# A change to a kernel

A Trainium2 kernel in Tile for eight cores. Each change is traced through the code before it is run; then its result is given, and at the end why.

## The inputs

From the reference program:

~~~python
kernel_name = 'mk_perceiver_d1_seqx_r8_e53472'
~~~

The reference program's inputs, by name, type and shape, before any split over the cores:

~~~text
x: bfloat16 [32, 64, 128]
ctx_1024: bfloat16 [32, 1601, 128]
L0_xattn_Wq: bfloat16 [128, 128]
L0_xattn_bq: bfloat16 [128]
L0_xattn_Wk: bfloat16 [128, 128]
L0_xattn_bk: bfloat16 [128]
L0_xattn_Wv: bfloat16 [128, 128]
L0_xattn_bv: bfloat16 [128]
L0_xattn_Wo: bfloat16 [128, 128]
L0_attn_w_qkv: bfloat16 [128, 384]
L0_attn_b_qkv: bfloat16 [384]
L0_attn_a_q: bfloat16 [8, 16]
L0_attn_b_q: bfloat16 [16, 8]
L0_attn_a_v: bfloat16 [8, 16]
L0_attn_b_v: bfloat16 [16, 8]
L0_attn_w_proj: bfloat16 [128, 128]
L0_attn_b_proj: bfloat16 [128]
L0_ffn_gate_w: bfloat16 [8, 128]
L0_ffn_w1: bfloat16 [8, 512, 128]
L0_ffn_w2: bfloat16 [8, 128, 512]
L0_ffn_w3: bfloat16 [8, 512, 128]
~~~

## The kernel

This version passes the check below.

~~~python
import concourse.bass as bass
from concourse import mybir
from concourse.kernels.custom_comms.mesh import tile_mesh_allgather_device
F32 = mybir.dt.float32
BF = mybir.dt.bfloat16
AF = mybir.ActivationFunctionType
ALU = mybir.AluOpType
AX = mybir.AxisListType
B, N, E, H, M = 4, 64, 128, 16, 1601
SCALE = 8 ** -0.5
SHIFT, KAPQ, KAPK = -72.0, 5.75, 9.5
SSHIFT, SKAP = -60.0, 7.0
RDLO, RDHI = 1e-37, 1e32
NF = 6
GROUPS = ((0, 1), (2, 3))
LAST = len(GROUPS) - 1
NACC = 5
NFIRST = 5
SHARD = ("core_a", "core_b", "hbm")
def input_shard_spec():
    return {"x": (SHARD, None, None), "ctx_1024": (SHARD, None, None)}
def bc(ap, axis, n):
    return ap.unsqueeze(axis).broadcast_to([*ap.shape[:axis], n, *ap.shape[axis:]])
class K:
    def __init__(self, tc, ins, outs):
        self.tc, self.nc, self.ins, self.outs = tc, tc.nc, ins, outs
        self.exact = False
        self.tiles = self.npu = 0
        self.starting = 0
    def sb(self, shape, dt, name, tag=None, bufs=None):
        kw = {}
        self.tiles += 1
        if self.exact:
            name, tag = "X" + name, "X" + (tag or name)
        if bufs:
            kw["bufs"] = bufs
        return self.pool.tile(shape, dt, name=name, tag=tag or name, **kw)
    def pkv(self, shape, dt=F32):
        return self.psk.tile(shape, dt, name="pk", tag="pk")
    def pu(self, shape):
        self.npu += 1
        if self.npu % 4 in (1, 2):
            return self.pkv(shape)
        return self.psu.tile(shape, F32, name="pu", tag="pu")
    def pub(self, shape):
        return self.psu.tile(shape, F32, name="pu", tag="pu")
    def pc(self, shape):
        return self.psc.tile(shape, F32, name="pc", tag="pc")
    def pm(self, shape, dt=F32, g=0):
        if not self.in_main:
            return self.psc.tile(shape, dt, name="pc", tag="pc")
        if self.starting:
            self.starting += 1
            if self.starting % 3:
                return self.pss.tile(shape, dt, name="s", tag="s")
        return self.psm.tile(shape, dt, name="pm", tag="pm")
    def load(self):
        nc, ins = self.nc, self.ins
        nc.scalar.preload_act_table_set("exp_and_others")
        self.ctxT = [self.sb([128, M], BF, f"ctxT{b}") for b in range(B)]
        self.xin = self.sb([128, 2, E], BF, "xin")
        self.wnat = self.sb([128, 4, E], BF, "wnat")
        self.rowsA = self.sb([4, E], BF, "rowsA")
        self.rowq = self.sb([1, E], BF, "rowq")
        self.rowsB = self.sb([12, E], BF, "rowsB")
        self.wqkv = self.sb([128, 384], BF, "wqkv")
        self.wproj = self.sb([128, E], BF, "wproj")
        self.bproj = self.sb([1, E], BF, "bproj")
        self.w1T = self.sb([128, 4096], BF, "w1T")
        self.w3T = self.sb([128, 4096], BF, "w3T")
        self.w2T = self.sb([128, 4, 1024], BF, "w2T")
        def ctx(b, lo, hi):
            nc.sync.dma_start_transpose(out=self.ctxT[b][:, lo:hi], in_=ins["ctx_1024"][b][lo:hi, :])
        def wl(q, i, k):
            q.dma_start(out=self.wnat[:, i, :], in_=ins["L0_xattn_" + k][:, :])
        nc.scalar.dma_start(out=self.xin[:], in_=ins["x"].rearrange("(g b) n d -> (b n) g d", b=2))
        ctx(0, 0, 512)
        wl(nc.sync, 1, "Wq")
        wl(nc.scalar, 0, "Wk")
        wl(nc.scalar, 2, "Wv")
        ctx(0, 512, 1600)
        nc.sync.dma_start(out=self.rowsA[:], in_=ins["ctx_1024"][:, 1600, :])
        for b in range(1, B):
            ctx(b, 0, 1600)
        nc.sync.dma_start_transpose(out=self.w1T[:], in_=ins["L0_ffn_w1"].rearrange("e h d -> (e h) d"))
        nc.sync.dma_start_transpose(out=self.w3T[:], in_=ins["L0_ffn_w3"].rearrange("e h d -> (e h) d"))
        nc.sync.dma_start_transpose(out=self.w2T[:], in_=ins["L0_ffn_w2"].rearrange("e d h -> (e d) h"))
        self.consts0()
    def load2(self):
        nc, ins = self.nc, self.ins
        g = nc.gpsimd
        row = lambda n, lo, hi, at: g.dma_start(out=self.rowsB[at : at + (hi - lo) // 128, :], in_=ins[n][lo:hi].rearrange("(o d) -> o d", d=128))
        g.dma_start(out=self.wnat[:, 3, :], in_=ins["L0_xattn_Wo"][:, :])
        row("L0_xattn_bv", 0, 128, 0)
        row("L0_attn_b_qkv", 0, 384, 1)
        g.dma_start(out=self.rowsB[4:12, :], in_=ins["L0_ffn_gate_w"][:, :])
        g.dma_start(out=self.wqkv[:], in_=ins["L0_attn_w_qkv"][:, :])
        g.dma_start(out=self.wproj[:], in_=ins["L0_attn_w_proj"][:, :])
        g.dma_start(out=self.bproj[:], in_=ins["L0_attn_b_proj"].rearrange("(o d) -> o d", o=1))
        self.lora = {}
        for k in ("q", "v"):
            a = self.sb([8, 16], BF, "la" + k)
            b_ = self.sb([16, 8], BF, "lb" + k)
            g.dma_start(out=a[:], in_=ins["L0_attn_a_" + k][:, :])
            g.dma_start(out=b_[:], in_=ins["L0_attn_b_" + k][:, :])
            self.lora[k] = (a, b_)
    def consts0(self):
        g = self.nc.gpsimd
        g.dma_start(out=self.rowq[:], in_=self.ins["L0_xattn_bq"].rearrange("(o d) -> o d", o=1))
        self.half = self.sb([128, 1], F32, "half")
        g.memset(self.half[:], -0.5)
        self.ident = self.sb([128, 128], BF, "ident")
        g.memset(self.ident[:], 0.0)
        g.affine_select(out=self.ident[:], in_=self.ident[:], pattern=[[-1, 128]], base=0, channel_multiplier=1, compare_op=ALU.not_equal, fill=1.0)
        m16 = self.sb([128, 16], BF, "m16")
        g.memset(m16[:], 1.0)
        g.affine_select(out=m16[:], in_=m16[:], pattern=[[-8, 16]], base=0, channel_multiplier=1, compare_op=ALU.is_ge, fill=0.0)
        g.affine_select(out=m16[:], in_=m16[:], pattern=[[8, 16]], base=7, channel_multiplier=-1, compare_op=ALU.is_ge, fill=0.0)
        self.m16 = m16
    def consts1(self):
        v = self.nc.vector
        self.vaug = [self.sb([128, 13, 8, 17], BF, f"vaug{b}") for b in range(B)]
        self.v2aug = [self.sb([128, 8, 17], BF, f"v2aug{b}") for b in range(len(GROUPS))]
        for t in self.vaug:
            v.memset(t[:, :, :, 16:17], 1.0)
        for t, bs in zip(self.v2aug, GROUPS):
            if len(bs) == 2:
                v.memset(t[:, :, 16:17], 1.0)
            else:
                v.memset(t[:], 0.0)
                for i in range(2):
                    v.memset(t[64 * i : 64 * i + 64, 4 * i : 4 * i + 4, 16:17], 1.0)
        self.ones1 = self.sb([128, 1], BF, "ones1")
        v.memset(self.ones1[:], 1.0)
        v.memset(self.res[0][:, E:], 0.0)
        self.ones = self.sb([1, 128], BF, "ones")
        v.memset(self.ones[:], 1.0)
    def masks(self):
        nc = self.nc
        m16 = self.m16
        self.mask8 = self.sb([128, 8, 64], BF, "mask8")
        nc.vector.tensor_tensor(out=self.mask8[:], in0=bc(m16[:, 0:8], 2, 64), in1=bc(m16[:, 8:16], 2, 64), op=ALU.add)
        self.par = self.sb([128, 2], F32, "par")
        nc.vector.tensor_reduce(out=self.par[:], in_=m16[:].rearrange("p (a b) -> p b a", b=2), axis=AX.X, op=ALU.add)
    def prep_w(self, i):
        nc = self.nc
        ps = self.pm([128, E], BF)
        nc.tensor.transpose(ps[:], self.wnat[:, i, :], self.ident[:])
        nc.vector.tensor_copy(self.wT[:, i, :], ps[:])
    def prep_rows(self):
        nc = self.nc
        ps = self.pm([128, 4], BF)
        nc.tensor.transpose(ps[:], self.rowsA[:], self.ident[0:4, 0:4])
        self.colsA = self.sb([128, 4], BF, "colsA")
        nc.vector.tensor_copy(self.colsA[:], ps[:])
    def prep2(self):
        nc = self.nc
        self.prep_w(3)
        yield
        ps = self.pm([128, 12], BF)
        nc.tensor.transpose(ps[:], self.rowsB[:], self.ident[0:12, 0:12])
        self.cols = self.sb([128, 12], BF, "cols")
        nc.vector.tensor_copy(self.cols[:], ps[:])
        self.gateT = self.cols[:, 4:12]
        self.wo2 = self.sb([128, 2, E], BF, "wo2")
        self.wp2 = self.sb([128, 2, E], BF, "wp2")
        for hh in range(2):
            nc.vector.tensor_scalar(out=self.wo2[:, hh, :], in0=self.wT[:, 3, :], scalar1=self.par[:, hh : hh + 1], scalar2=None, op0=ALU.mult)
            nc.vector.tensor_scalar(out=self.wp2[:, hh, :], in0=self.wproj[:], scalar1=self.par[:, hh : hh + 1], scalar2=None, op0=ALU.mult)
        yield
        i8 = self.ident[0:8, 0:8]
        r8 = self.sb([8, 16, 8], BF, "r8")
        nc.vector.tensor_copy(r8[:], bc(i8, 1, 16))
        self.wqv = self.sb([128, 2, E], BF, "wqv")
        self.bqv = self.sb([128, 1], BF, "bqv")
        self.bqrow = self.sb([1, E], BF, "bqrow")
        for i, k in enumerate(("q", "v")):
            a, b_ = self.lora[k]
            bt = self.sb([16, 16, 8], BF, "bt" + k)
            nc.vector.tensor_copy(bt[:], bc(b_[:], 1, 16))
            yield
            ps = self.pm([16, 128])
            nc.tensor.matmul(ps[:], a[:], r8[:].rearrange("p a b -> p (a b)"), start=True, stop=True)
            aT = self.sb([16, 128], BF, "aT" + k)
            nc.vector.tensor_scalar(out=aT[:], in0=ps[:], scalar1=2.0, scalar2=None, op0=ALU.mult)
            yield
            ps2 = self.pm([128, 128])
            nc.tensor.matmul(ps2[:], aT[:], bt[:].rearrange("p a b -> p (a b)"), start=True, stop=True)
            m = self.sb([128, 16, 8], F32, "bdf" + k)
            nc.vector.tensor_tensor(out=m[:], in0=ps2[:].rearrange("p (a b) -> p a b", b=8), in1=bc(self.m16[:], 2, 8), op=ALU.mult)
            mb = self.sb([128, 128], BF, "bdm" + k)
            nc.vector.tensor_add(mb[:], m[:].rearrange("p a b -> p (a b)"), self.ident[:])
            wsl = self.wqkv[:, 0:128] if k == "q" else self.wqkv[:, 256:384]
            yield
            ps3 = self.pm([128, 128], BF)
            nc.tensor.transpose(ps3[:], wsl, self.ident[:])
            wt = self.sb([128, 128], BF, "wt" + k)
            nc.vector.tensor_copy(wt[:], ps3[:])
            yield
            ps4 = self.pm([128, 256])
            nc.tensor.matmul(ps4[:, 0:128], wt[:], mb[:], start=True, stop=True)
            col = self.cols[:, 1 + 2 * i : 2 + 2 * i]
            if k == "q":
                nc.tensor.matmul(ps4[0:1, 128:256], col, mb[:], start=True, stop=True)
                nc.vector.tensor_copy(self.bqrow[:], ps4[0:1, 128:256])
            else:
                nc.tensor.matmul(ps4[:, 128:129], mb[:], col, start=True, stop=True)
                nc.vector.tensor_copy(self.bqv[:], ps4[:, 128:129])
            nc.vector.tensor_copy(self.wqv[:, i, :], ps4[:, 0:128])
            yield
        ps = self.pm([128, 2, E])
        nc.tensor.matmul(ps[:, 0, :], self.cols[:, 0:1].broadcast_to([128, 128]), self.wT[:, 3, :], start=True, stop=True)
        nc.tensor.matmul(ps[:, 1, :], self.bqv[:].broadcast_to([128, 128]), self.wproj[:], start=True, stop=False)
        nc.tensor.matmul(ps[:, 1, :], self.ones[:], self.bproj[:], start=False, stop=True)
        self.crow = self.sb([128, 2, E], F32, "crow")
        nc.vector.tensor_copy(self.crow[:], ps[:])
        xc = self.sb([128, 2, E], F32, "xc")
        nc.gpsimd.tensor_tensor(xc[:], self.xin[:], bc(self.crow[:, 0, :], 1, 2), ALU.add)
        self.xc = [xc[:, g, :] for g in range(2)]
        yield
    def layernorm(self, x, tag, g=0):
        nc = self.nc
        nt = x.shape[0]
        tag = f"{tag}{nt}"
        st = self.sb([nt, 6], F32, "st" + tag, bufs=2)
        mv = self.sb([nt, 2], F32, "mv" + tag, bufs=2)
        nc.vector.bn_stats(st[:], x)
        nc.vector.bn_aggr(mv[:], st[:])
        ve = self.sb([nt, 1], F32, "ve" + tag, bufs=2)
        nc.vector.tensor_scalar(out=ve[:], in0=mv[:, 1:2], scalar1=1e-5, scalar2=None, op0=ALU.add)
        rs = self.sb([nt, 1], F32, "rs" + tag, bufs=2)
        if tag[0] == "b" and g == 0 and not self.exact:
            self.hold = self.last_bd.ins
        nc.gpsimd.tensor_tensor(rs[:], ve[:], self.half[:nt], ALU.pow)
        yield
        if tag[0] != "a" or g:
            yield
        if tag[0] == "a" and g:
            yield
        xn = self.sb([nt, E], BF, "xn" + tag, bufs=2)
        nc.vector.tensor_scalar(out=xn[:], in0=x, scalar1=mv[:, 0:1], scalar2=rs[:, 0:1], op0=ALU.subtract, op1=ALU.mult)
        yield
        ps = self.pm([128, nt], BF, g)
        nc.tensor.transpose(ps[:], xn[:], self.ident[:nt, :nt])
        t = self.sb([128, nt], BF, "tp" + tag, bufs=2)
        nc.vector.tensor_copy(t[:], ps[:])
        self.xnat = xn
        yield
        return t
    def qproj(self, w, row, xnT, ps):
        self.nc.tensor.matmul(ps, row, self.ones[:, : xnT.shape[1]], start=True, stop=False, skip_group_check=True)
        self.nc.tensor.matmul(ps, w, xnT, start=False, stop=True, skip_group_check=True)
    def clamp(self, out, x, kap):
        self.nc.vector.tensor_scalar(out=out, in0=x, scalar1=kap, scalar2=-kap, op0=ALU.min, op1=ALU.max)
    def blockdiag(self, q, tag, eng):
        bd = self.sb([128, 8, 64], BF, tag, bufs=2)
        self.last_bd = eng.tensor_tensor(out=bd[:], in0=bc(q, 1, 8), in1=self.mask8[:], op=ALU.mult)
        return bd
    def q_pair(self, g):
        nc = self.nc
        xnT = yield from self.layernorm(self.xin[:, g, :], "a", g)
        ps = self.pm([128, 128])
        self.qproj(self.wT[:, 1, :], self.rowq[:], xnT[:], ps[:])
        qc = self.sb([128, 128], BF, "qca", bufs=2)
        self.clamp(qc[:], ps[:], KAPQ)
        self.chk_q.append(qc)
        if g:
            yield
        for bp in range(2):
            self.bds[2 * g + bp] = self.blockdiag(qc[:, 64 * bp : 64 * bp + 64], f"bda{bp}", nc.gpsimd if g or bp else nc.vector)
    def kmat(self, b, c0):
        lo, hi = c0 * 128, min(M, c0 * 128 + 512)
        ps = self.pkv([128, 512])
        self.nc.tensor.matmul(ps[:, : hi - lo], self.wT[:, 0, :], self.ctxT[b][:, lo:hi], start=True, stop=True)
        return ps
    def kevac(self, b, c0, ps):
        lo, hi = c0 * 128, min(M, c0 * 128 + 512)
        if b not in self.kt:
            self.kt[b] = self.sb([128, M], BF, f"kt{b}")
        src = ps[:, : hi - lo]
        if self.starting:
            raw = self.sb([128, 512], BF, "kraw")
            self.nc.scalar.copy(raw[:], src)
            src = raw[:]
        self.clamp(self.kt[b][:, lo:hi], src, KAPK)
    def kv(self, b):
        nc = self.nc
        for c0 in range(0, 13, 4):
            lo, hi = c0 * 128, min(M, c0 * 128 + 512)
            if c0 == 8:
                nc.vector.tensor_copy(self.ctxT[b][:, 1600:1601], self.colsA[:, b : b + 1])
            if b + c0 > 0:
                self.kevac(b, c0, self.kmat(b, c0))
                yield
            ps = self.pkv([128, 4, 8, 16])
            nch = min(4, 13 - c0)
            for j in range(nch):
                k0, k1 = (c0 + j) * 128, min(M, (c0 + j) * 128 + 128)
                nc.tensor.matmul(ps[: k1 - k0, j].rearrange("p a b -> p (a b)"), self.ctxT[b][:, k0:k1], self.wT[:, 2, :], start=True, stop=True)
            kp = 128 if nch == 4 else 65
            nc.vector.tensor_copy(self.vaug[b][:kp, c0 : c0 + nch, :, 0:16], ps[:kp, :nch])
            yield
    def scores(self, b, c):
        nc = self.nc
        k0, k1 = c * 128, min(M, c * 128 + 128)
        kp = k1 - k0
        bdf = self.bds[b][:].rearrange("p a n -> p (a n)")
        s = self.pss.tile([128, 1024], F32, name="s", tag="s")
        for i in range(2):
            nc.tensor.matmul(s[:kp, i * 512 : i * 512 + 512], self.kt[b][64 * i : 64 * i + 64, k0:k1], bdf[64 * i : 64 * i + 64, :], start=True, stop=True)
        return s, kp, (b, c)
    def exp(self, s, kp, _):
        p = self.sb([128, 1024], BF, "p", bufs=6)
        self.nc.scalar.activation(p[:kp, :], s[:kp, :], AF.Exp, scale=SCALE, bias=SHIFT)
        return p
    def av(self, b, c, kp, p):
        if c == 0:
            pool, tag = (self.psy, "py") if self.exact else (self.pso, "po")
            self.po[b] = pool.tile([128, 8, 48], F32, name=tag, tag=tag)
        po = self.po[b]
        v = self.vaug[b][:kp, c].rearrange("p a b -> p (a b)")
        for hp in range(8):
            n = min(48, 136 - 17 * hp)
            self.nc.tensor.matmul(po[:, hp, 0:n], p[:kp, hp * 128 : hp * 128 + 128], v[:, 17 * hp : 17 * hp + n], start=(c == 0 and hp == 0), stop=(c == 12 and hp == 7), skip_group_check=True)
    def normalise1(self, po, tag, at):
        nc = self.nc
        rd = self.chk_rd[:, at]
        nc.vector.reciprocal(rd, po[:, :, 16])
        on = self.sb([128, 8, 16], BF, "on" + tag, bufs=2)
        nc.vector.tensor_tensor(out=on[:], in0=po[:, :, 0:16], in1=bc(rd, 2, 16), op=ALU.mult)
        return on
    def absmax(self, out, x):
        self.nc.vector.tensor_reduce(out=out, in_=x, axis=AX.X, op=ALU.max, apply_absolute_value=True)
    def flag(self, i, x, op, limit):
        junk = self.sb([128, 64], BF, "junk", bufs=2)
        self.nc.vector.tensor_scalar(out=junk[:, : x.shape[1]], in0=x, scalar1=limit, scalar2=0.0, op0=op, op1=ALU.max, accum_out=self.res[0][:, E + i : E + i + 1])
    def checks_main(self):
        self.chk_k = self.sb([128, 16], F32, "chk_k")
        for j in range(16):
            b, lo = j // 4, j % 4 * 512
            self.absmax(self.chk_k[:, j : j + 1], self.kt[b][:, lo : min(M, lo + 512)])
            yield
    def checks_tail(self):
        cq = self.sb([128, 2], F32, "cq")
        for i, qc in enumerate(self.chk_q):
            self.absmax(cq[:, i : i + 1], qc[:])
        for i in range(2):
            self.absmax(self.chk_s[:, i : i + 1], self.self0[i][:])
        self.flag(0, self.chk_k[:], ALU.is_ge, KAPK)
        self.flag(1, cq[:], ALU.is_ge, KAPQ)
        self.flag(2, self.chk_s[:], ALU.is_ge, SKAP)
        rd = self.chk_rd[:].rearrange("p a b -> p (a b)")
        self.flag(3, rd, ALU.is_gt, RDHI)
        self.flag(4, rd, ALU.is_lt, RDLO)
    def normalise2(self, on, tag, g=0):
        nc = self.nc
        if tag[0] == "x":
            ps = self.pkv([128, 128], BF)
        elif tag == "last":
            ps = self.psu.tile([128, 128], BF, name="pu", tag="pu")
        else:
            ps = self.pm([128, 128], BF, g)
        nc.tensor.transpose(ps[:], on[:].rearrange("p a b -> p (a b)"), self.ident[:])
        t = self.sb([128, 128], BF, "ot" + tag, bufs=2)
        nc.vector.tensor_copy(t[:], ps[:])
        return t
    def project(self, ots, w2, g):
        ps = self.pm([64 * len(ots), 128], F32, g)
        for bp in range(len(ots)):
            for hh in range(2):
                self.nc.tensor.matmul(ps[64 * bp : 64 * bp + 64, :], ots[bp][:, hh * 64 : hh * 64 + 64], w2[:, hh, :], start=(hh == 0), stop=(hh == 1))
        return ps
    def self_scores(self, kc, bd, s):
        for i in range(2):
            for bp in range(2):
                self.nc.tensor.matmul(s[i][64 * bp : 64 * bp + 64, :], kc[64 * i : 64 * i + 64, bp * 64 : bp * 64 + 64], bd[bp][64 * i : 64 * i + 64].rearrange("p a n -> p (a n)"), start=True, stop=True)
    def after(self, i, first, why):
        self.tc.add_manual_dep(i.ins, first.ins.name, mybir.DependencyInfo(mybir.DependencyClass.NoSync, mybir.DependencyReason.DATA), reason=why)
        return i
    def self_exp(self, out, s):
        i = self.nc.scalar.activation(out, s, AF.Exp, scale=SCALE, bias=SSHIFT)
        return i if self.in_main else self.after(i, self.last_silu, "exp's table follows the first silus'")
    def tail(self, g):
        nc = self.nc
        bs = GROUPS[g]
        nb = len(bs)
        nt = 64 * nb
        def sb(shape, dt, name):
            return self.sb(shape, dt, f"{name}_{nt}", bufs=2)
        ps = self.project([self.ots[b] for b in bs], self.wo2, g)
        x1 = sb([nt, E], F32, "x1")
        nc.vector.tensor_add(x1[:], ps[:], self.xc[g])
        xnT = yield from self.layernorm(x1[:], "b", g)
        x1c = sb([nt, E], F32, "x1c")
        nc.gpsimd.tensor_tensor(x1c[:], x1[:], self.crow[:nt, 1, :], ALU.add)
        ps = self.pm([128, 3, 128], F32, g)
        psq = self.pm([128, 128], F32, g)[:, :nt] if g == LAST else ps[:, 0, :nt]
        self.qproj(self.wqv[:, 0, :], self.bqrow[:], xnT[:], psq)
        nc.tensor.matmul(ps[:, 1, :nt], self.wqkv[:, 128:256], xnT[:], start=True, stop=True)
        for i in range(2 // nb):
            vc = slice(64 * i, 64 * i + 64) if nb == 1 else slice(0, 128)
            nc.tensor.matmul(ps[64 * i : 64 * i + nt, 2, vc], xnT[:], self.wqv[:, 1, vc], start=True, stop=True)
        qc = sb([128, nt], BF, "qcb")
        if self.exact:
            nc.vector.tensor_copy(qc[:], psq)
        else:
            self.clamp(qc[:], psq, SKAP)
        bd = [] if self.exact else [self.blockdiag(qc[:, bp * 64 : bp * 64 + 64], f"bdb{bp}", nc.vector) for bp in range(nb)]
        kc = sb([128, nt], BF, "kc")
        if self.exact:
            nc.vector.tensor_copy(kc[:], ps[:, 1, :nt])
        else:
            self.clamp(kc[:], ps[:, 1, :nt], SKAP)
        va = self.v2aug[g]
        v = ps[:, 2, :].rearrange("p (a b) -> p a b", b=16)
        if nb == 2:
            nc.vector.tensor_copy(va[:, :, 0:16], v)
        else:
            for i in range(2):
                nc.vector.tensor_copy(va[64 * i : 64 * i + 64, 4 * i : 4 * i + 4, 0:16], v[64 * i : 64 * i + 64, 4 * i : 4 * i + 4])
        yield
        if self.exact:
            p = self.sb([128, 1024], BF, "p", bufs=2)
            for bp in range(nb):
                bdx, mx = self.exact_max(qc[:, bp * 64 : bp * 64 + 64], kc[:, bp * 64 : bp * 64 + 64], 64)
                self.exact_p(p, bdx, mx, kc[:, bp * 64 : bp * 64 + 64], 64 * bp)
        elif self.in_main:
            self.self0 = (qc, kc)
            self.extra = (kc, bd)
            while self.extra is not None:
                yield
            p = self.p2
            yield
        else:
            p = self.sb([128, 1024], BF, "p", bufs=6)
            sc = [self.pm([128, 512], F32, g) for i in range(2)]
            self.self_scores(kc, bd, sc)
            self.at_exp = True
            yield
            for i in range(2):
                self.last_exp = self.self_exp(p[:, 512 * i : 512 * i + 512], sc[i][:])
        ons = []
        for bp in range(nb):
            po = self.pkv([128, 8, 17]) if bp and self.in_main else self.pm([128, 8, 17], F32, g)
            for hp in range(8):
                r, c = (slice(64 * bp, 64 * bp + 64), hp * 128) if nb == 2 else (slice(0, 128), hp % 4 * 128)
                nc.tensor.matmul(po[:, hp, :], p[r, c : c + 128], va[r, hp, :], start=(hp == 0), stop=(hp == 7), skip_group_check=True)
            ons.append(self.normalise1(po, "b", B + bs[bp]))
        yield
        ots = []
        for bp in range(nb):
            ots.append(self.normalise2(ons[bp], "xb" if bp and self.in_main else "b", g))
        yield
        ps = self.project(ots, self.wp2, g)
        x2 = sb([nt, E], F32, "x2")
        nc.vector.tensor_add(x2[:], ps[:], x1c[:])
        xT = yield from self.layernorm(x2[:], "c", g)
        xn = self.xnat
        ps = self.pm([nt, 8], F32, g)
        nc.tensor.matmul(ps[:], xT[:], self.gateT, start=True, stop=True)
        sc = sb([nt, 8], F32, "sc")
        nc.vector.tensor_copy(sc[:], ps[:])
        top = sb([nt, 8], F32, "top")
        nc.vector.max(top[:], sc[:])
        mid = sb([nt, 1], F32, "mid")
        nc.vector.tensor_scalar(out=mid[:], in0=top[:, 0:1], scalar1=top[:, 1:2], scalar2=-0.5, op0=ALU.add, op1=ALU.mult)
        yield
        ex = sb([nt, 8], F32, "ex")
        nc.scalar.activation(ex[:], sc[:], AF.Tanh, bias=mid[:, 0:1])
        em = sb([nt, 8], F32, "em")
        nc.vector.tensor_scalar(out=em[:], in0=sc[:], scalar1=top[:, 1:2], scalar2=0.5, op0=ALU.is_ge, op1=ALU.mult)
        yield
        cw = self.sb([nt, 8], F32, f"cw{g}")
        nc.vector.scalar_tensor_tensor(out=cw[:], in0=ex[:], scalar=1.0, in1=em[:], op0=ALU.add, op1=ALU.mult)
        if g == LAST or self.exact:
            self.moe_in[g] = (x2, xT, cw)
            ne = 8 - NACC
            dg = sb([nt, ne, nt], BF, "dg3")
            nc.gpsimd.tensor_tensor(out=dg[:], in0=bc(self.ident[:nt, :nt], 1, ne), in1=bc(cw[:, NACC:], 2, nt), op=ALU.mult)
            self.xdg = (xn, dg)
            if not self.exact:
                self.absmax(self.chk_s[:, 2:3], qc[:])
                self.absmax(self.chk_s[:, 3:4], kc[:])
                self.checks_tail()
            return
        dg = sb([nt, 8, nt], BF, "dg")
        nc.gpsimd.tensor_tensor(out=dg[:], in0=bc(self.ident[:nt, :nt], 1, 8), in1=bc(cw[:], 2, nt), op=ALU.mult)
        for _ in range(3):
            yield
        xw = self.sb([128, 8, nt], BF, f"xw{g}")
        per = 512 // nt
        for e in range(0, 8, per):
            ps = self.pm([128, 512], F32, g) if self.in_main else self.pu([128, 512])
            nc.tensor.matmul(ps[:], xn[:], dg[:, e : e + per].rearrange("p a b -> p (a b)"), start=True, stop=True)
            dst = xw[:, e : e + per].rearrange("p a b -> p (a b)")
            if self.in_main:
                nc.vector.tensor_copy(dst, ps[:])
            else:
                nc.scalar.copy(dst, ps[:])
            yield
        self.moe_in[g] = (x2, xT, xw)
    def silu(self, out, a):
        self.last_silu = self.nc.scalar.activation(out, a, AF.Silu)
        if self.at_exp and not self.exact:
            self.after(self.last_silu, self.last_exp, "silu's table follows exp's")
    def keep_warm(self, ps, n):
        for _ in range(n):
            self.nc.tensor.matmul(ps[:], self.zeros[:, 0:128], self.zeros[:], start=True, stop=True)
    def up0(self, at):
        x2, xT, xw = self.moe_in[0]
        tl = self.pu([128, 2, 256])
        for k in range(2):
            for j in range(2):
                e, c = divmod(at + j, 4)
                w = (self.w1T, self.w3T)[k][:, e * 512 + c * 128 : e * 512 + c * 128 + 128]
                self.nc.tensor.matmul(tl[:, k, j * 128 : j * 128 + 128], w, xT[:] if k == 0 else xw[:, e, :], start=True, stop=True)
        return tl
    def moe0(self, e0, e1):
        nc = self.nc
        x2, xT, xw = self.moe_in[0]
        if e0 == 0:
            self.py0 = self.psy.tile([128, 128], F32, name="py", tag="py")
        py = self.py0
        for at in range(4 * e0, 4 * e1, 2):
            tl = self.up.pop(at, None) or self.up0(at)
            e = at // 4
            u = self.sb([128, 256], BF, "u256", bufs=4)
            h = self.sb([128, 256], BF, "h256", bufs=6)
            self.silu(u[:], tl[:, 0])
            if at % 4 == 0 or at in (2, 6):
                nc.vector.tensor_tensor(out=h[:], in0=u[:], in1=tl[:, 1], op=ALU.mult)
            else:
                bs = self.sb([128, 256], BF, "bs256", bufs=3)
                nc.scalar.copy(bs[:], tl[:, 1])
                nc.gpsimd.tensor_tensor(out=h[:], in0=u[:], in1=bs[:], op=ALU.mult)
            for j in range(2):
                e, c = divmod(at + j, 4)
                nc.tensor.matmul(py[:], h[:, j * 128 : j * 128 + 128], self.w2T[:, c, e * 128 : e * 128 + 128], start=(at + j == 0), stop=(at + j == 31), skip_group_check=True)
        if e1 == 8:
            nc.vector.tensor_add(self.res[0][:, :E], py[:], x2[:])
    def moe1(self, g=LAST):
        nc = self.nc
        x2, xT, cw = self.moe_in[g]
        self.macc = x2
        hs = {}
        tl = {}
        def up(e, k):
            bank = (self.pkv, self.pc)[k] if e % 3 < 2 else self.pub
            t = tl[e, k] = bank([128, 512])
            for c in range(4):
                nc.tensor.matmul(t[:, c * 128 : c * 128 + 128], (self.w1T, self.w3T)[k][:, e * 512 + c * 128 : e * 512 + c * 128 + 128], xT[:] if k == 0 or e < NACC else self.xwl[:, e - NACC], start=True, stop=True)
        def gate(e):
            u = self.sb([128, 512], BF, "u512", bufs=4)
            h = hs[e] = self.sb([128, 512], BF, "h512", bufs=5)
            n = 256 if e == 7 else 512
            for lo in range(0, 512, n):
                part = slice(lo, lo + n)
                self.silu(u[:, part], tl[e, 0][:, part])
                nc.vector.tensor_tensor(out=h[:, part], in0=u[:, part], in1=tl[e, 1][:, part], op=ALU.mult)
        def down(e):
            h = hs.pop(e)
            acc = self.macc
            if e <= NACC:
                self.mpy = self.psy.tile([128, 128], F32, name="py", tag="py")
            py = self.mpy
            for c in range(4):
                nc.tensor.matmul(py[:], h[:, c * 128 : c * 128 + 128], self.w2T[:, c, e * 128 : e * 128 + 128], start=(c == 0 and e <= NACC), stop=(c == 3 and (e < NACC or e == 7)), skip_group_check=True)
            if e < NACC:
                nacc = self.sb([128, E], F32, "acc", bufs=3)
                yc = self.sb([128, E], F32, "yc", bufs=2)
                nc.scalar.activation(yc[:], py[:], AF.Copy, scale=cw[:, e : e + 1])
                nc.gpsimd.tensor_tensor(nacc[:], yc[:], acc[:], ALU.add)
                self.macc = nacc
            elif e == 7:
                nc.vector.tensor_tensor(out=self.res[g][:, :E], in0=py[:], in1=acc[:], op=ALU.add)
        up(0, 0)
        for e in range(8):
            if e < 7:
                up(e + 1, 0)
            if e == 2:
                xn, dg = self.xdg
                ps = self.psy.tile([128, 128 * (8 - NACC)], F32, name="py", tag="py")
                nc.tensor.matmul(ps[:], xn[:], dg[:].rearrange("p a b -> p (a b)"), start=True, stop=True)
                self.xwl = self.sb([128, 8 - NACC, 128], BF, "xwl")
                nc.vector.tensor_copy(self.xwl[:].rearrange("p a b -> p (a b)"), ps[:])
            up(e, 1)
            gate(e)
            if e >= 3:
                down(e - 3)
        for e in (5, 6, 7):
            down(e)
    def finish_batch(self, b):
        on = self.normalise1(self.po[b], "x", b)
        yield
        yield
        self.ots[b] = self.normalise2(on, "x")
        self.done.add(b)
        yield
    def exact_max(self, q, kT, nk):
        nc = self.nc
        bd = self.sb([128, 16, 64], BF, "bd", bufs=2)
        nc.vector.tensor_tensor(out=bd[:], in0=bc(q, 1, 16), in1=bc(self.m16[:], 2, 64), op=ALU.mult)
        nm = self.sb([128, 8], BF, "nm", bufs=2)
        for hp in range(8):
            np_ = (nk + 511) // 512
            mx = self.sb([128, 4], F32, "mx", bufs=2)
            for i in range(np_):
                w = min(512, nk - 512 * i)
                ps = self.pu([128, 512])
                nc.tensor.matmul(ps[:, :w], bd[:, 2 * hp : 2 * hp + 2].rearrange("p a n -> p (a n)"), kT[:, 512 * i : 512 * i + w], start=True, stop=True)
                nc.vector.tensor_reduce(out=mx[:, i : i + 1], in_=ps[:, :w], axis=AX.X, op=ALU.max)
            m = self.sb([128, 1], F32, "m", bufs=2)
            nc.vector.tensor_reduce(out=m[:], in_=mx[:, :np_], axis=AX.X, op=ALU.max)
            nc.vector.tensor_scalar(out=nm[:, hp : hp + 1], in0=m[:], scalar1=-1.0, scalar2=None, op0=ALU.mult)
        ps = self.pm([8, 128], BF)
        nc.tensor.transpose(ps[:], nm[:], self.ident[:])
        md = self.sb([8, 8, 128], BF, "md", bufs=2)
        nc.vector.tensor_tensor(out=md[:], in0=bc(ps[:], 1, 8), in1=bc(self.ident[0:8, 0:8], 2, 128), op=ALU.mult)
        return bd, md
    def exact_p(self, p, bd, md, kT, at):
        nc = self.nc
        kp = kT.shape[1]
        r = slice(at, at + kp)
        for i in range(2):
            ps = self.pu([128, 512])
            nc.tensor.matmul(ps[r, :], kT, bd[:, 8 * i : 8 * i + 8].rearrange("p a n -> p (a n)"), start=True, stop=False, skip_group_check=True)
            nc.tensor.matmul(ps[r, :], self.ones8[:, :kp], md[:, 4 * i : 4 * i + 4].rearrange("p a n -> p (a n)"), start=False, stop=True, skip_group_check=True)
            nc.scalar.activation(p[r, 512 * i : 512 * i + 512], ps[r, :], AF.Exp, scale=SCALE)
    def run_exact(self):
        nc = self.nc
        self.exact = True
        self.chk_rd = self.sb([128, 2 * B, 8], F32, "chk_rd")
        self.ones8 = self.sb([8, 128], BF, "ones8")
        nc.vector.memset(self.ones8[:], 1.0)
        qcs = []
        for g in range(2):
            it = self.layernorm(self.xin[:, g, :], "a")
            try:
                while True:
                    next(it)
            except StopIteration as e:
                xnT = e.value
            ps = self.pm([128, 128])
            self.qproj(self.wT[:, 1, :], self.rowq[:], xnT[:], ps[:])
            qc = self.sb([128, 128], BF, f"qc{g}")
            nc.vector.tensor_copy(qc[:], ps[:])
            qcs.append(qc)
        for b in range(B):
            kT = self.sb([128, M], BF, "kt", bufs=2)
            for lo in range(0, M, 512):
                hi = min(M, lo + 512)
                ps = self.pm([128, 512])
                nc.tensor.matmul(ps[:, : hi - lo], self.wT[:, 0, :], self.ctxT[b][:, lo:hi], start=True, stop=True)
                nc.vector.tensor_copy(kT[:, lo:hi], ps[:, : hi - lo])
            bd, md = self.exact_max(qcs[b // 2][:, b % 2 * 64 : b % 2 * 64 + 64], kT[:], M)
            for c in range(13):
                k0, k1 = c * 128, min(M, c * 128 + 128)
                p = self.sb([128, 1024], BF, "p", bufs=2)
                self.exact_p(p, bd, md, kT[:, k0:k1], 0)
                self.av(b, c, k1 - k0, p)
            self.ots[b] = self.normalise2(self.normalise1(self.po[b], "x", b), f"e{b}")
        for g in range(len(GROUPS)):
            for _ in self.tail(g):
                pass
            self.moe1(g)
    def run(self):
        tc, nc = self.tc, self.nc
        cores = [list(range(8))]
        with tc.sbuf_pool(name="sb", bufs=1) as self.pool:
            w = [E + NF, E]
            self.res = [self.sb([128, n], BF, f"res{g}") for g, n in enumerate(w)]
            eshape = [[128, 8, E + NF], [128, 8, 2, E]]
            every = [self.sb(n, BF, f"every{g}") for g, n in enumerate(eshape)]
            self.in_main = True
            self.wT = self.sb([128, 4, E], BF, "wT")
            self.kt, self.po, self.ots, self.bds, self.moe_in, self.acc = {}, {}, {}, {}, {}, {}
            self.chk_q = []
            self.chk_s = self.sb([128, 4], F32, "chk_s")
            self.chk_rd = self.sb([128, 2 * B, 8], F32, "chk_rd")
            psk = tc.psum_pool(name="psk", bufs=2)
            self.psk = psk.__enter__()
            with tc.psum_pool(name="pss", bufs=2) as self.pss, tc.psum_pool(name="pso", bufs=1) as self.pso, tc.psum_pool(name="psm", bufs=1) as self.psm:
                with tc.manual_schedule():
                    self.body()
            tc.hold_ready_signals(cores, self.hold)
            out = self.outs[0].rearrange("(r b) n d -> r b n d", b=B)
            def send(g, every):
                bs = GROUPS[g]
                dst = out[:, bs[0] : bs[-1] + 1]
                if g == 0:
                    tile_mesh_allgather_device(tc, every[:], self.res[g][:], "R p f -> S p R f", replica_groups=cores)
                    nc.sync.dma_start(out=dst.rearrange("r b n d -> (b n) r d"), in_=every[:, :, :E])
                else:
                    tile_mesh_allgather_device(tc, every[:64], self.res[g][:], "R (p t) f -> S p R t f", sizes={"t": 2}, replica_groups=cores)
                    nc.sync.dma_start(out=dst.rearrange("r b (m t) d -> (b m) r (t d)", t=2), in_=every[:64].rearrange("p r t f -> p r (t f)"))
            with tc.psum_pool(name="psy", bufs=2, reuse_waits="tile") as self.psy, tc.psum_pool(name="psc", bufs=2, reuse_waits="tile") as self.psc, tc.psum_pool(name="psu", bufs=2, reuse_waits="tile") as self.psu:
                self.end()
                send(0, every[0])
                ps = self.pm([1, 8, NF], F32, LAST)
                nc.tensor.matmul(ps[:], self.ones1[:], every[0][:, :, E:], start=True, stop=True)
                bad = self.sb([1, 1], mybir.dt.int32, "bad")
                nc.vector.tensor_reduce(out=bad[:], in_=ps[:].rearrange("p a b -> p (a b)"), axis=AX.X, op=ALU.max)
                send(1, every[1])
                rv = nc.values_load(bad[0:1, 0:1], min_val=0, max_val=128)
                with tc.If(rv != 0):
                    self.run_exact()
                    for g in range(len(GROUPS)):
                        send(g, self.sb(eshape[g], BF, f"every{g}"))
            psk.__exit__(None, None, None)
    def body(self):
        self.zeros = self.sb([128, 512], BF, "zeros")
        self.nc.vector.memset(self.zeros[:], 0.0)
        self.load()
        self.consts1()
        idle = self.pso.tile([128, 512], F32, name="po", tag="po")
        self.keep_warm(idle, 8)
        self.masks()
        self.starting = 2
        q0 = self.q_pair(0)
        next(q0)
        self.load2()
        next(q0)
        self.prep_w(0)
        kvg = (x for b in range(B) for x in self.kv(b))
        kvn = 1
        kps = self.kmat(0, 0)
        next(q0)
        self.prep_w(1)
        self.kevac(0, 0, kps)
        for _ in q0:
            pass
        self.starting = 0
        self.done = set()
        self.xrun = False
        def fillers():
            self.prep_rows()
            yield
            yield from self.q_pair(1)
            yield from self.prep2()
            while 1 not in self.done:
                yield
            yield from self.tail(0)
        fg = fillers()
        cg, cj = self.checks_main(), 0
        self.extra = self.self0 = None
        chunks = [(b, c) for b in range(B) for c in range(13)]
        self.keep_warm(idle, 5)
        s = self.scores(*chunks[0])
        self.prep_w(2)
        pend = []
        urgent, fresh = None, False
        t = 0
        while s is not None:
            if s[2] is None:
                self.p2 = self.sb([128, 1024], BF, "p", bufs=6)
                self.self_exp(self.p2[:], s[0][:])
            else:
                p = self.exp(*s)
            if s[2] is None:
                self.extra, self.xrun = None, False
            else:
                pend.append((*s[2], s[1], p))
            if self.extra and not self.xrun:
                self.xrun = True
                st = self.pss.tile([128, 1024], F32, name="s", tag="s")
                self.self_scores(*self.extra, (st[:, 0:512], st[:, 512:1024]))
                s = (st, 128, None)
            else:
                t += 1
                s = self.scores(*chunks[t]) if t < len(chunks) else None
            n0 = self.tiles
            if t < len(chunks) - 1 and not (urgent and fin == 0):
                next(fg, None)
            light = t > 45 or self.tiles == n0
            n = 0
            while len(pend) > (2 if t < 4 else 1) and n < 2 and not (fresh and pend[0][1] == 0):
                a = pend.pop(0)
                self.av(*a)
                n += 1
                if a[1] == 12:
                    urgent, fin, fresh = self.finish_batch(a[0]), a[0], True
                    next(urgent)
                    break
            else:
                if urgent:
                    next(urgent)
                    fresh = False
                    if fin in self.done:
                        urgent = None
            kvstep = kvn < min(32, (t + 5) * 8 / 13)
            if kvstep:
                next(kvg)
                kvn += 1
            early = 7 <= t < 12 or 17 <= t < 25
            if (early and (not kvstep or t % 2 == 0) or t > 45 or t >= 28 and light and not kvstep) and not urgent and kvn > min(31, 2 * cj + 1):
                next(cg, None)
                cj += 1
        for _ in fg:
            pass
        self.up = {at: self.up0(at) for at in (0, 2)}
        for a in pend:
            self.av(*a)
        self.on3 = self.normalise1(self.po[3], "x", 3)
        for _ in cg:
            pass
        self.fg = fg
        self.in_main = False
    def end(self):
        self.ots[3] = self.normalise2(self.on3, "last", LAST)
        self.at_exp = False
        chain = self.tail(LAST)
        while not self.at_exp:
            next(chain)
        self.at_exp = False
        for _ in self.fg:
            pass
        self.moe0(0, NFIRST)
        self.at_exp = True
        for _ in chain:
            pass
        self.moe0(NFIRST, 8)
        self.moe1()
def kernel(tc, ins, outs):
    K(tc, ins, outs).run()
~~~

## The check

Each version is built for the chip and then run in the instruction-level simulator with its race detector on. The run must end, and the outputs must be finite and agree with the reference within bounds. A version can fail by a data race, a semaphore race, a deadlock, NaN or inf, wrong values, a read of memory that it has not written, or a refusal by the build. The simulator fills memory that was never written with NaN and refuses most reads of bytes that still belong to an earlier tile. Tile gives a tile its slot at its first write; tiles of one tag take their slots in the order in which the code first writes them, while other ready work may be reordered; a deadlock over slots is found when the kernel is built.

## Change 1, to the kernel above

~~~diff
--- before.py
+++ after.py
@@ -335,11 +335,18 @@
         junk = self.sb([128, 64], BF, "junk", bufs=2)
         self.nc.vector.tensor_scalar(out=junk[:, : x.shape[1]], in0=x, scalar1=limit, scalar2=0.0, op0=op, op1=ALU.max, accum_out=self.res[0][:, E + i : E + i + 1])
     def checks_main(self):
-        self.chk_k = self.sb([128, 16], F32, "chk_k")
+        g = self.nc.gpsimd
+        acc = self.sb([128, 512], BF, "chk_acc")
         for j in range(16):
             b, lo = j // 4, j % 4 * 512
-            self.absmax(self.chk_k[:, j : j + 1], self.kt[b][:, lo : min(M, lo + 512)])
-            yield
+            x = self.kt[b][:, lo : min(M, lo + 512)]
+            a = acc[:, : x.shape[1]]
+            g.tensor_tensor(a, x, a if j else self.zeros[:], ALU.abs_max)
+            yield
+        for n in (256, 128):
+            g.tensor_tensor(acc[:, :n], acc[:, :n], acc[:, n : 2 * n], ALU.abs_max)
+        self.chk_k = self.sb([128, 1], F32, "chk_k")
+        self.absmax(self.chk_k[:], acc[:, :128])
     def checks_tail(self):
         cq = self.sb([128, 2], F32, "cq")
         for i, qc in enumerate(self.chk_q):
@@ -768,10 +775,8 @@
             else:
                 t += 1
                 s = self.scores(*chunks[t]) if t < len(chunks) else None
-            n0 = self.tiles
             if t < len(chunks) - 1 and not (urgent and fin == 0):
                 next(fg, None)
-            light = t > 45 or self.tiles == n0
             n = 0
             while len(pend) > (2 if t < 4 else 1) and n < 2 and not (fresh and pend[0][1] == 0):
                 a = pend.pop(0)
@@ -791,8 +796,7 @@
             if kvstep:
                 next(kvg)
                 kvn += 1
-            early = 7 <= t < 12 or 17 <= t < 25
-            if (early and (not kvstep or t % 2 == 0) or t > 45 or t >= 28 and light and not kvstep) and not urgent and kvn > min(31, 2 * cj + 1):
+            if t >= 14 and kvn > min(31, 2 * cj + 1):
                 next(cg, None)
                 cj += 1
         for _ in fg:
~~~

### Trace

1. The diff has three hunks.
 - `checks_main`: the vector engine's 16 `absmax` reductions into `chk_k[:, j]` become 16 GpSimd `tensor_tensor` calls with `ALU.abs_max` into a new SBUF tile `chk_acc` [128, 512] bf16. Two in-place folds follow, then one vector `absmax` into `chk_k`, now [128, 1].
 - Main loop, first part: `n0` and `light` go.
 - Main loop, second part: `early` goes, and the gate on `next(cg, None)` becomes `t >= 14 and kvn > min(31, 2 * cj + 1)`.
 - No PSUM tile, pool, hand-written semaphore or loop bound is touched.

2. Are any removed names still read? `light` was used only in the removed condition, and `n0` only in `light`. `early` was used only in the same `if`. `self.tiles` is still counted in `sb` and nobody now compares it. `urgent`, `fin`, `fresh` and `kvstep` keep their assignments; `kvstep` still guards `next(kvg)`. No NameError arises.

3. Shapes in the loop.
 - j = 0: b = 0, lo = 0, x = `kt[0][:, 0:512]`, a = `acc[:, :512]`, second input `zeros[:]` [128, 512]. All three are 512 wide.
 - j = 3: lo = 1536, hi = min(1601, 2048) = 1601, x is 65 wide, a = `acc[:, :65]`. They match.
 - j = 4: b = 1, lo = 0, 512 wide again.
 - j = 15: b = 3, lo = 1536, 65 wide.
 - Folds: n = 256 takes `acc[:, :256]` and `acc[:, 256:512]`; n = 128 takes `acc[:, :128]` and `acc[:, 128:256]`.
 Every operand pair agrees and stays inside 512 columns.

4. Is every byte of `acc` written before it is read? The j = 0 call writes all 512 columns and takes `zeros` instead of `acc`, so nothing unwritten enters. `zeros` is a [128, 512] bf16 tile, bufs=1 under its own tag, written by `self.nc.vector.memset(self.zeros[:], 0.0)` at the head of `body`. No other tile takes that tag, so its contents are still zero at t = 14. The 65-wide trips leave columns 65 to 511 holding earlier maxima, which is what a running maximum wants. The folds read only columns written at j = 0 or later.

5. Can `checks_main` read a `kt` chunk whose write has not yet been issued in the code?
 The `kv` generator skips the K half for b = 0, c0 = 0, which was done by `self.kevac(0, 0, kps)`. Its first step is therefore V of chunk 0; step 2 is K of chunk 1, step 3 its V, and in general K of chunk m is step 2m. `kvn` starts at 1 and rises by one per step, so steps done = kvn - 1.
 - cj = 0: the gate needs kvn > 1, and chunk 0 was written before the loop.
 - cj = 5: the gate needs kvn >= 12, hence 11 steps; K of chunk 5 is step 10. Done.
 - cj = 15: min(31, 31) = 31, kvn >= 32, 31 steps; K of chunk 15 is step 30. Done.
 `kevac` creates `self.kt[b]` at the batch's first chunk, so the dictionary lookup succeeds too. Old and new gates share this `kvn` clause. The dropped clauses concern load only: `urgent`, `light` and `early` mention no data that `cg` reads.

6. Does the generator reach its end, so that `chk_k` exists? It has 16 yields; the 17th `next` runs the folds, creates `chk_k` and ends. At cj = 16 the gate is kvn > 31, and kvn does reach 32, since `min(32, (t + 5) * 8 / 13)` is 32 from t = 47. Whatever is left is drained by `for _ in cg: pass` before `in_main` turns false. `next(cg, None)` on an exhausted generator does nothing. `checks_tail` reads `self.chk_k` only from `tail(LAST)` in `end`, after that. In `run_exact` the call is behind `if not self.exact`. The name is always set first.

7. Does `flag(0, self.chk_k[:], ALU.is_ge, KAPK)` accept one column? `junk[:, : x.shape[1]]` becomes `junk[:, :1]`, and `accum_out` still writes `res[0][:, E:E+1]`. With op1 max over one element, the flag is 1 if the value is at least 9.5, else 0. A true maximum over the 16 chunks gives the same answer as sixteen maxima flagged together.

8. Rounding: `kt` is bf16 and clamped to ±9.5, and 9.5 is exact in bf16. Taking absolute values and maxima selects existing bf16 values, so `acc` in bf16 loses nothing. A clamped element yields exactly 9.5 and still trips `is_ge`. If `abs_max` had a weaker meaning than max(|a|, |b|), only the fallback trigger would change; the main outputs do not depend on it when no clamp is hit.

9. Operand legality on GpSimd. All operands are SBUF tiles: `kt`, `zeros`, `acc`. The Trainium skill's PSUM page forbids GpSimd any PSUM operand, and none is present. All start at partition 0 with bf16 elements at even offsets, so they are element-aligned. The positional form (out, in0, in1, op) matches `nc.gpsimd.tensor_tensor(xc[:], self.xin[:], ...)`. Whether `ALU.abs_max` is accepted for a GpSimd `tensor_tensor` is not shown; the Trainium skill does not say. The printed code uses add, mult and pow there. This stays an open risk, kept in the odds.

10. Ordering on the Pool queue. Trip j reads and writes `acc`, which trip j - 1 wrote, on partitions 0 to 127. The GPSIMD page warns that consecutive Pool instructions are not a barrier between Q7 cores when one reads partitions another core wrote. Here each lane reads its own partition, so core k rereads only partitions 16k to 16k+15. The dependence is also a RAW on a Tile tile, which Tile tracks from its access history. The in-place folds have output identical to in0 and disjoint from in1, so there is no partial overlap. The final vector `absmax` reads `acc` across engines; Tile places that wait. The `kt` writes by vector before the Pool reads get the same treatment, and each `kt{b}` has its own tag and is written once per column.

11. Can the new Pool work close a cycle? Inside `manual_schedule` the additions stand in code order, and each waits only on things earlier in that order: `kevac` on vector, the earlier `acc` write, the memset. Later Pool work such as `rs` in `layernorm` or `xc` queues behind them and is delayed, not blocked. `self.hold` is still `last_bd` at tail(0)'s first layernorm, the `q_pair(1)` blockdiag, which waits on none of the new instructions. No slot of a rotating tag is held by the new code: `chk_acc` has one tile under its own tag.

12. Space: `chk_acc` adds 1024 bytes per partition and `chk_k` shrinks from 64 bytes. The large tiles (`ctxT`, `kt`, `vaug` at about 13 to 14 KiB each, the three FFN weights at 8 KiB each, `p` at 12 KiB) are far from 208 KiB, so the growth is small.

13. Weighing: no race, unwritten read, cycle or wrong index turned up. The riskiest new access is GpSimd's read of `kt[b]` chunk j, closed by `kvn > min(31, 2 * cj + 1)` with K of chunk m at step 2m. The remaining doubt is the build's acceptance of `abs_max` on GpSimd. The forecast is a pass, with refusal by the build as the main alternative.

Verdict before the run: it passes the check (chance of passing: 82 in 100).

### Result

The version was refused by the build.

~~~text
AssertionError: tensor_tensor on nc.gpsimd: abs_max with in0 dt.bfloat16, in1 dt.bfloat16 and out dt.bfloat16 has no Pool-engine datapath: with a floating-point out the Pool engine runs only pow, or add, subtract and mult on floating-point inputs (neuron-cc: NCC_IBIR766 "the Pool engine only supports pow/add/subtract/mult for float TensorTensor", or NCC_IXCG966 / NCC_IXCG083 when in0 is a 32- or 64-bit integer); use nc.vector.tensor_tensor
~~~

## Why change 1 failed

Another version passed the same check. Against the failing version:

~~~diff
--- before.py
+++ after.py
@@ -335,25 +335,30 @@
         junk = self.sb([128, 64], BF, "junk", bufs=2)
         self.nc.vector.tensor_scalar(out=junk[:, : x.shape[1]], in0=x, scalar1=limit, scalar2=0.0, op0=op, op1=ALU.max, accum_out=self.res[0][:, E + i : E + i + 1])
     def checks_main(self):
-        g = self.nc.gpsimd
+        v = self.nc.vector
         acc = self.sb([128, 512], BF, "chk_acc")
-        for j in range(16):
-            b, lo = j // 4, j % 4 * 512
-            x = self.kt[b][:, lo : min(M, lo + 512)]
-            a = acc[:, : x.shape[1]]
-            g.tensor_tensor(a, x, a if j else self.zeros[:], ALU.abs_max)
-            yield
+        last = None
+        for j in range(17):
+            if last is not None:
+                n = last.shape[1]
+                v.tensor_tensor(out=acc[:, :n], in0=last[:], in1=acc[:, :n] if j > 1 else self.zeros[:], op=ALU.max)
+            if j < 16:
+                b, lo = j // 4, j % 4 * 512
+                x = self.kt[b][:, lo : min(M, lo + 512)]
+                last = self.sb([128, x.shape[1]], BF, f"sq{x.shape[1]}", bufs=3)
+                self.nc.gpsimd.tensor_tensor(last[:], x, x, ALU.mult)
+                yield
         for n in (256, 128):
-            g.tensor_tensor(acc[:, :n], acc[:, :n], acc[:, n : 2 * n], ALU.abs_max)
+            v.tensor_tensor(out=acc[:, :n], in0=acc[:, :n], in1=acc[:, n : 2 * n], op=ALU.max)
         self.chk_k = self.sb([128, 1], F32, "chk_k")
-        self.absmax(self.chk_k[:], acc[:, :128])
+        v.tensor_reduce(out=self.chk_k[:], in_=acc[:, :128], axis=AX.X, op=ALU.max)
     def checks_tail(self):
         cq = self.sb([128, 2], F32, "cq")
         for i, qc in enumerate(self.chk_q):
             self.absmax(cq[:, i : i + 1], qc[:])
         for i in range(2):
             self.absmax(self.chk_s[:, i : i + 1], self.self0[i][:])
-        self.flag(0, self.chk_k[:], ALU.is_ge, KAPK)
+        self.flag(0, self.chk_k[:], ALU.is_ge, 0.995 * KAPK * KAPK)
         self.flag(1, cq[:], ALU.is_ge, KAPQ)
         self.flag(2, self.chk_s[:], ALU.is_ge, SKAP)
         rd = self.chk_rd[:].rearrange("p a b -> p (a b)")
@@ -796,7 +801,7 @@
             if kvstep:
                 next(kvg)
                 kvn += 1
-            if t >= 14 and kvn > min(31, 2 * cj + 1):
+            if (t >= 17 and (t % 2 == 0 or t > 26)) and not urgent and kvn > min(31, 2 * cj + 1):
                 next(cg, None)
                 cj += 1
         for _ in fg:
~~~

The deciding rule comes from the message: with a floating-point out, a Pool `tensor_tensor` runs only pow, or add, subtract and mult on floating-point inputs.

The change sends another op there: `g.tensor_tensor(a, x, a if j else self.zeros[:], ALU.abs_max)`, with `g = self.nc.gpsimd`. `kt`, `zeros` and `chk_acc` are all BF tiles, which matches the dtypes reported. The j = 0 call, built when the loop's gate first opens, is likely the one named. The two folds, `g.tensor_tensor(acc[:, :n], ...)`, use the same op and dtypes, so they break the rule as well.

The repair keeps only `self.nc.gpsimd.tensor_tensor(last[:], x, x, ALU.mult)` on Pool. It moves the running maximum and the folds to `v.tensor_tensor(..., op=ALU.max)`. That cures the fault.

Squares replace absolute values, so the flag's limit changes too. A clamped 9.5 squares to 90.25, whose bf16 neighbours are 90.0 and 90.5; both exceed 0.995 * 90.25 = 89.79875. The next smaller bf16 value, 9.4375, squares to about 89.07 and stays below the limit. The check therefore still flags exactly the entries that `kt` stores as 9.5 or -9.5.

On a chip. The build refuses this version, so no program exists and nothing reaches a chip.

The trace in hindsight. Step 9 named the right risk but did not settle it, and step 13's forecast of a pass was wrong. Step 9 noted that "Whether `ALU.abs_max` is accepted for a GpSimd `tensor_tensor` is not shown" and that the printed code uses "add, mult and pow there", then left the point in the odds at 82. Memory, alignment and argument order were tested, but support for the op on that engine was not.

The printed code gave a warning: every Pool `tensor_tensor` uses add, mult or pow, while `ALU.min`, `ALU.max` and the comparisons in arithmetic calls run on `nc.vector`. The GPSIMD page lists max among elementwise work to keep off GPSIMD for speed and states no such refusal; the message is stricter.

Step 6 is right that the bound on `kvn` is 32 from t = 47. `kvn` itself reaches 32 one step sooner: with `kvn` at 31, the test `31 < 51 * 8 / 13` already holds at t = 46.

To carry over. When an elementwise op moves from the vector engine to `nc.gpsimd`, check the ALU op together with its dtypes: a `tensor_tensor` there with a floating-point out takes only pow, or add, subtract and mult on floating-point inputs.
